# A change to a kernel

A Trainium2 kernel in Tile. Each change is traced through the code before it is run; then its result is given, and at the end why.

## The inputs

From the reference program:

~~~python
kernel_name = 'mk_xattn_seq_d2_seqx_r4_660aa7'
~~~

The reference program's inputs, by name, type and shape:

~~~text
x: float32 [16, 256, 256]
ctx_1024: float32 [16, 256, 256]
mask_BxS2_bf1: bool [16, 256]
L0_xattn_Wq: float32 [256, 256]
L0_xattn_Wk: float32 [256, 256]
L0_xattn_Wv: float32 [256, 256]
L0_xattn_Wo: float32 [256, 256]
L0_xattn_g_q: float32 [256]
L0_xattn_g_c: float32 [256]
L0_xattn_g_out: float32 [256]
L1_xattn_ln1_g: float32 [256]
L1_xattn_ln1_b: float32 [256]
L1_xattn_sa_wq: float32 [256, 256]
L1_xattn_sa_bq: float32 [256]
L1_xattn_sa_wk: float32 [256, 256]
L1_xattn_sa_bk: float32 [256]
L1_xattn_sa_wv: float32 [256, 256]
L1_xattn_sa_bv: float32 [256]
L1_xattn_sa_wo: float32 [256, 256]
L1_xattn_sa_bo: float32 [256]
L1_xattn_ln2_g: float32 [256]
L1_xattn_ln2_b: float32 [256]
L1_xattn_ca_wq: float32 [256, 256]
L1_xattn_ca_bq: float32 [256]
L1_xattn_ca_wk: float32 [256, 256]
L1_xattn_ca_bk: float32 [256]
L1_xattn_ca_wv: float32 [256, 256]
L1_xattn_ca_bv: float32 [256]
L1_xattn_ca_wo: float32 [256, 256]
L1_xattn_ca_bo: float32 [256]
L1_xattn_ln3_g: float32 [256]
L1_xattn_ln3_b: float32 [256]
L1_xattn_fc1_w: float32 [256, 1024]
L1_xattn_fc1_b: float32 [1024]
L1_xattn_fc2_w: float32 [1024, 256]
L1_xattn_fc2_b: float32 [256]
~~~

## The kernel

This version passes the check below. Parts that the changes do not touch are left out, as marked.

~~~python
from contextlib import ExitStack
import concourse.bass as bass
import concourse.tile as tile
from concourse import mybir
from concourse.masks import make_identity
from concourse._compat import with_exitstack
F32 = mybir.dt.float32
U8 = mybir.dt.uint8
I32 = mybir.dt.int32
AF = mybir.ActivationFunctionType
ALU = mybir.AluOpType
AX = mybir.AxisListType
P = 128
B, S, D = 16, 256, 256
H, HD = 16, 16
FF = 1024
NC = S // P
KC = D // P
NT = H // 4
SCALE = HD ** -0.5
EPS_RMS = 1e-6
EPS_LN = 1e-5
BIG = 2.0 ** 66
SUM_HIGH = 1e20
N_ATT = 3 * B
ORDER = [int(n) for n in "000001010102210210210121021012210101021212122222"]
Y_LIVE = 8
PT_LIVE = 6
(V_GQ, V_GC, V_G1, V_B1, V_G2, V_B2, V_G3, V_B3, V_FC1B, V_QK) = (
    0, 2, 4, 6, 8, 10, 12, 14, 16, 24,
)
NVEC = 32
(R_SAV, R_CAV, R_SAO, R_CAO, R_FC2, R_GOUT) = range(0, 6 * D, D)
NROW = 6 * D
SWAP = [(i // HD) * HD + (i + HD // 2) % HD for i in range(32)]
@with_exitstack
def xattn_kernel(
# ... lines 38 to 40 left out
    y: bass.AP,
    xt: bass.AP,
    yt: bass.AP,
    mask: bass.AP,
    w0: list,
    w0_o: bass.AP,
    sa: list,
    sa_o: bass.AP,
    ca: list,
    ca_o: bass.AP,
    fc1: bass.AP,
    fc2: bass.AP,
    vecs: bass.AP,
    rows: bass.AP,
# ... lines 55 to 57 left out
):
    nc = tc.nc
    const = ctx.enter_context(tc.tile_pool(name="const", bufs=1))
    small = ctx.enter_context(tc.tile_pool(name="small", bufs=4))
    work = tc.alloc_tile_pool(name="work", bufs=2)
    def ctile(shape, name, dtype=F32):
        return const.tile(shape, dtype, tag=name, name=name)
    ident = ctile([P, P], "ident")
    make_identity(nc, ident)
    cur = ctile([P, B * NC, D], "cur")
    def rows_of(b):
        return cur[:, NC * b : NC * b + NC, :]
    ys = {}
    xTs = {}
    yTs = {}
    def load_x(b):
        xTs[b] = work.tile([P, KC, S], F32, tag="xT", name=f"xT{b}", bufs=3)
        nc.sync.dma_start(out=xTs[b], in_=xt[b].rearrange("(k p) s -> p k s", p=P))
        nc.sync.dma_start(out=rows_of(b), in_=x[b].rearrange("(c p) d -> p c d", p=P))
    def load_y(b):
        yTs[b] = work.tile([P, KC, S], F32, tag="yT", name=f"yT{b}", bufs=Y_LIVE)
        nc.sync.dma_start(out=yTs[b], in_=yt[b].rearrange("(k p) s -> p k s", p=P))
        ys[b] = work.tile([P, NC, D], F32, tag="y", name=f"y{b}", bufs=3)
        nc.sync.dma_start(out=ys[b], in_=y[b].rearrange("(c p) d -> p c d", p=P))
    def load(b):
        load_x(b)
        load_y(b)
    def load_w(t, aps, eng):
        at = 0
        for a in aps:
            m = a.shape[1]
            eng.dma_start(out=t[:, :, at : at + m], in_=a.rearrange("(k p) n -> p k n", p=P))
            at += m
    vec = ctile([P, NVEC + 2], "vec")
    nc.scalar.dma_start(out=vec, in_=vecs)
    w0_sb = ctile([P, KC, 3 * D], "w0")
    load_w(w0_sb[:, :, : 2 * D], w0[:2], nc.scalar)
    load_x(0)
    load_y(0)
    mask_u8 = ctile([P, B * NC], "mask_u8", U8)
    w0o_sb = ctile([P, KC, D], "w0o")
    sa_sb = ctile([P, KC, 3 * D], "sa")
    sao_sb = ctile([P, KC, D], "sao")
    ca_sb = ctile([P, KC, 3 * D], "ca")
    cao_sb = ctile([P, KC, D], "cao")
    fc1_sb = ctile([P, KC, FF], "fc1")
    fc2_sb = ctile([P, FF // P, D], "fc2")
    nhalf = ctile([P, NC], "nhalf")
    nc.gpsimd.memset(nhalf, -0.5)
    turn_sb = ctile([P, 2 * S], "turn")
    cos_t, sin_t = turn_sb[:, 0:S], turn_sb[:, S : 2 * S]
    parity = [vec[:, NVEC + i : NVEC + i + 1] for i in range(2)]
    bias_sb = ctile([P, NROW], "bias")
    rope_sb = ctile([P, NC, 2, HD], "rope")
    seen = ctile([P, 2, 2 * H], "seen")
    nc.gpsimd.memset(seen, 0.0)
    dram = ctx.enter_context(tc.tile_pool(name="dram", bufs=2, space=bass.MemoryType.DRAM))
    vas = [ctile([P, NC, H, 32], f"va_{i}") for i in range(2)]
    psS = tc.alloc_tile_pool(name="psS", bufs=2, space=bass.MemoryType.PSUM)
    psA = tc.alloc_tile_pool(name="psA", bufs=1, space=bass.MemoryType.PSUM)
    psD = tc.alloc_tile_pool(name="psD", bufs=3, space=bass.MemoryType.PSUM)
    def dense_ps():
        return psD.tile([P, 512], F32, tag="d", name="d")
    mask01 = ctile([P, B * NC], "mask01")
    pads = []
    for i in range(2):
        pads.append([ctile([P, 32], f"pad{i}_{j}") for j in range(2)])
        nc.gpsimd.memset(pads[i][0], 0.0)
    zeros = work.tile([P, 512], F32, tag="inv", name="zeros")
    nc.gpsimd.memset(zeros, 0.0)
    qk_bias = ctile([P, 4, KC], "qk_bias")
    fb1 = ctile([P, FF // P], "fb1")
    def fold_bias(items):
        ps = dense_ps()
        for k in range(KC):
            for j, (t, at, vcol) in enumerate(items):
                nc.tensor.matmul(
                    ps[32 * j : 32 * j + 32, :D],
                    lhsT=vec[:, vcol + k : vcol + k + 1].to_broadcast([P, 32]),
                    rhs=t[:, k, at : at + D],
                    start=(k == 0), stop=(k == KC - 1), skip_group_check=True,
                )
        sb = work.tile([P, 2 * D], F32, tag="a", name="fold")
        nc.scalar.copy(sb[:, :D], ps[:, :D])
        hop = dram.tile([4, D], F32, tag="fold", name="fold_hop")
        nc.sync.dma_start(out=hop, in_=sb[0:P:32, :D])
        return hop
    def fold_back(hop):
        cols = small.tile([P, 4, KC], F32, tag="cols", name="cols")
        nc.sync.dma_start(
            out=cols.rearrange("p j t -> p (j t)"),
            in_=hop.rearrange("j (m p) -> p (j m)", p=P),
        )
        return cols
    qk_cols = vec[:, V_QK : V_QK + 8].rearrange("p (n t) -> p n t", t=KC)
    def fold_sa(cols):
        nc.vector.tensor_tensor(qk_bias[:, 0:2], cols[:, 0:2], qk_cols[:, 0:2], ALU.add)
    def fold_ca(cols):
        nc.vector.tensor_tensor(qk_bias[:, 2], cols[:, 0], qk_cols[:, 2], ALU.add)
        nc.vector.tensor_copy(qk_bias[:, 3], qk_cols[:, 3])
    def fold_fc1(cols):
        nc.vector.tensor_tensor(
            fb1.rearrange("p (j t) -> p j t", t=KC), cols,
            vec[:, V_FC1B : V_FC1B + FF // P].rearrange("p (j t) -> p j t", t=KC), ALU.add,
        )
    def fold_v():
        ps = dense_ps()
        for k in range(KC):
            for j in range(0, P, 32):
                nc.tensor.matmul(
                    ps[j : j + 32, :D],
                    lhsT=vec[:, V_B1 + k : V_B1 + k + 1].to_broadcast([P, 32]),
                    rhs=sa_sb[:, k, 2 * D : 3 * D],
                    start=(k == 0), stop=(k == KC - 1), skip_group_check=True,
                )
        row = bias_sb[:, R_SAV : R_SAV + D]
        nc.vector.tensor_tensor(row, ps[:, :D], row, ALU.add)
    def fold_gain(w, cols, vcol, chunks=range(KC), eng=nc.vector):
        for k in chunks:
            eng.tensor_scalar(
                w[:, k, cols], w[:, k, cols], vec[:, vcol + k : vcol + k + 1], None, ALU.mult
            )
    def inv_sqrt(src, eps, tag, r=None):
        if r is None:
            r = small.tile([P, NC], F32, tag=f"r_{tag}", name=f"r_{tag}")
        nc.gpsimd.tensor_scalar(r, src, eps, None, ALU.add)
        nc.gpsimd.tensor_tensor(r, r, nhalf, ALU.pow)
        return r
    def mean_squares(src, tag):
        ms = small.tile([P, NC], F32, tag=f"ms_{tag}", name=f"ms_{tag}")
        for c in range(NC):
            sq = work.tile([P, D], F32, tag="sq", name="sq", bufs=1)
            nc.vector.scalar_tensor_tensor(
                sq, src[:, c, :], 1.0 / D, src[:, c, :], ALU.mult, ALU.mult,
                accum_out=ms[:, c : c + 1],
            )
        return ms
    def ln_stats(src):
        st = small.tile([P, NC, 6], F32, tag="bst", name="bst")
        mv = small.tile([P, NC, 2], F32, tag="bmv", name="bmv")
        for c in range(NC):
            nc.vector.bn_stats(st[:, c, :], src[:, c, :])
            nc.vector.bn_aggr(mv[:, c, :], st[:, c, :])
        return mv, inv_sqrt(mv[:, :, 1], EPS_LN, "ln")
    def ln_apply(src, mv, r, pool):
        xn = pool.tile([P, NC, D], F32, tag="xn", name="xn")
        for c in range(NC):
            nc.vector.tensor_scalar(
                xn[:, c, :], src[:, c, :], mv[:, c, 0:1], r[:, c : c + 1],
                ALU.subtract, ALU.mult,
            )
        return xn
    def turned(src, name, pool, tag, bufs):
        ps = dense_ps()
        for c in range(NC):
            for k in range(KC):
                nc.tensor.transpose(
                    ps[:, k * S + c * P : k * S + (c + 1) * P],
                    src[:, c, k * P : (k + 1) * P], ident,
                )
        t = pool.tile([P, KC, S], F32, tag=tag, name=name, bufs=bufs)
        nc.scalar.copy(t.rearrange("p k s -> p (k s)"), ps)
        return t
    def add_bias(t, row):
        nc.gpsimd.tensor_tensor(
            t, t, bias_sb[:, row : row + D].unsqueeze(1).to_broadcast([P, NC, D]), ALU.add
        )
    def by_feature(src, w, at, ts=range(KC)):
        ps = dense_ps()
        for t in ts:
            for k in range(KC):
                for j in range(0, P, 32):
                    nc.tensor.matmul(
                        ps[j : j + 32, t * S : (t + 1) * S],
                        lhsT=w[:, k, at + t * P + j : at + t * P + j + 32], rhs=src[:, k, :],
                        start=(k == 0), stop=(k == KC - 1), skip_group_check=True,
                    )
        return ps.rearrange("p (t s) -> p t s", s=S)
    def by_token(src, w, at):
        ps = dense_ps()
        for c in range(NC):
            for k in range(KC):
                for j in range(0, P, 32):
                    nc.tensor.matmul(
                        ps[j : j + 32, c * D : (c + 1) * D],
                        lhsT=src[:, k, c * P + j : c * P + j + 32], rhs=w[:, k, at : at + D],
                        start=(k == 0), stop=(k == KC - 1), skip_group_check=True,
                    )
        return ps.rearrange("p (c d) -> p c d", d=D)
    class Att:
        def __init__(self, i):
            self.i = i
            self.layer = ORDER[i]
            self.b = ORDER[:i].count(self.layer)
            self.causal = self.layer == 1
            self.w = (w0_sb, sa_sb, ca_sb)[self.layer]
            self.w_o = (w0o_sb, sao_sb, cao_sb)[self.layer]
            self.x = rows_of(self.b)
            self.va = vas[i % 2]
            if self.causal:
                self.blocks = [[(0, 0)], [(0, 1), (1, 1)], [(1, 0)]]
                self.parts = [[(0, 0)], [(0, 1)], [(1, 1), (1, 0)]]
            else:
                self.blocks = [[(t, kc)] for t in range(KC) for kc in range(NC)]
                self.parts = self.blocks
            self.pts = {}
        def stats_x(self):
            self.pad = pads[self.b % 2]
            self.rx = self.pad[0][:, :NC]
            inv_sqrt(mean_squares(self.x, "x"), EPS_RMS, "x", self.rx)
        def stats_y(self):
            self.ry = inv_sqrt(mean_squares(ys.pop(self.b), "y"), EPS_RMS, "y")
            self.sy = small.tile([P, NC], F32, tag="sy", name="sy")
            nc.gpsimd.tensor_scalar(self.sy, self.ry, SCALE, 1.0, ALU.mult, ALU.mult)
        def stats(self):
            if self.layer == 0:
                self.stats_x()
                self.stats_y()
            else:
                self.mv, self.r = ln_stats(self.x)
        def spread(self):
            self.rq = work.tile([P, S], F32, tag="rq", name="rq")
            ps = psA.tile([P, 2, S], F32, tag="A", name="A").rearrange("p i s -> p (i s)")
            for c in range(NC):
                for j in range(0, P, 32):
                    nc.tensor.matmul(
                        ps[j : j + 32, c * P : (c + 1) * P],
                        lhsT=self.rx[:, c : c + 1].to_broadcast([P, 32]), rhs=ident,
                        start=True, stop=True, skip_group_check=True,
                    )
            nc.scalar.copy(self.rq, ps[:, :S])
        def send(self):
            if self.layer == 0 and self.i > 1:
                nc.vector.transpose(self.pad[1], self.pad[0])
                self.rq_hop = dram.tile([S], F32, tag="rq", name="rq_hop")
                for c in range(NC):
                    nc.sync.dma_start(
                        out=self.rq_hop[c * P : (c + 1) * P].rearrange("(g j) -> g j", j=32),
                        in_=self.pad[1][c:P:32],
                    )
        def receive(self):
            if self.layer == 0 and self.i > 1:
                self.rq = work.tile([P, S], F32, tag="rq", name="rq")
                nc.sync.dma_start(out=self.rq, in_=self.rq_hop.partition_broadcast(P))
        def norm(self):
            if self.layer > 0:
                self.xn = ln_apply(self.x, self.mv, self.r, work)
        def keep(self):
            if self.layer > 0:
                add_bias(self.x, R_SAO if self.layer == 1 else R_CAO)
        def turn(self):
            if self.layer == 0:
                self.hT = xTs.pop(self.b)
            else:
                self.hT = turned(self.xn, "hT", work, "hT", 2)
            self.kvT = self.hT if self.layer == 1 else yTs[self.b]
        def rotated(self, ps, n):
            bias = qk_bias[:, 2 * (self.layer - 1) + n, :]
            a = work.tile([P, KC, S], F32, tag="a", name="a")
            for t in range(KC):
# ... lines 318 to 320 left out
            u = work.tile([P, KC, S], F32, tag="u", name="u", bufs=1)
# ... lines 322 to 324 left out
            for t, table in ((a, cos_t), (u, sin_t)):
                nc.vector.tensor_tensor(
                    t, t, table.unsqueeze(1).to_broadcast([P, KC, S]), ALU.mult
                )
            return a, u
        def q(self):
            ps = by_feature(self.hT, self.w, 0)
            self.qm = work.tile([P, KC, 2, S], F32, tag="qm", name="qm", bufs=2)
            if self.layer == 0:
                rq = self.rq.unsqueeze(1).to_broadcast([P, KC, S])
                for i in range(2):
                    nc.vector.scalar_tensor_tensor(
# ... lines 337 to 339 left out
            a, u = self.rotated(ps, 0)
            nc.vector.tensor_tensor(a, a, u, ALU.add)
            for i in range(2):
                nc.vector.tensor_scalar(self.qm[:, :, i, :], a, parity[i], None, ALU.mult)
        def first_qk(self):
            self.qm = work.tile([P, KC, 2, S], F32, tag="qm", name="qm", bufs=2)
            self.kT = work.tile([P, KC, S], F32, tag="kT", name="kT", bufs=2)
# ... lines 347 to 356 left out
        def k(self):
            ps = by_feature(self.kvT, self.w, D)
            self.kT = work.tile([P, KC, S], F32, tag="kT", name="kT", bufs=2)
            if self.layer > 0:
                a, u = self.rotated(ps, 1)
                nc.vector.tensor_tensor(self.kT, a, u, ALU.add)
            else:
                nc.scalar.copy(self.kT, ps)
# ... lines 365 to 387 left out
        def scores(self, n):
# ... lines 389 to 393 left out
            pss = [psS.tile([P, 2, 512], F32, tag="S", name="S") for g in range(2)]
# ... lines 395 to 405 left out
            for ps in pss:
                pt = work.tile([P, 2, 512], F32, tag="pt", name="pt", bufs=PT_LIVE)
# ... lines 408 to 420 left out
        def values(self, n):
            for unit in self.parts[n]:
                self.value(*unit)
        def value(self, t, kc):
# ... lines 425 to 429 left out
            if first:
                self.av = psA.tile([P, 2, S], F32, tag="A", name="A")
# ... lines 432 to 439 left out
            if final and t == 0:
                self.av_sb = work.tile([P, KC, 2, S], F32, tag="av", name="av")
                self.sums = work.tile([P, 2, 2 * H], F32, tag="sums", name="sums")
                self.oT = work.tile([P, KC, S], F32, tag="oT", name="oT")
                self.hop = dram.tile([KC, 2, P, S], F32, tag="hop", name="hop")
                self.take(t, nc.scalar.copy)
        def take(self, t, copy):
            av = self.av_sb[:, t]
            copy(av, self.av)
            nc.sync.dma_start(out=self.hop[t].rearrange("i p q -> p i q"), in_=av)
        def end(self, copy=nc.vector.tensor_copy):
            self.take(1, copy)
            heads = self.hop.rearrange("t i (r e) q -> (t i r) e q", e=32)
            nc.sync.dma_start(
                out=self.sums[:, 0],
                in_=heads[:, HD, :].rearrange("g (a b) -> g a b", b=2 * H),
            )
            for t in range(KC):
                nc.sync.dma_start(out=self.oT[:, t], in_=heads[8 * t : 8 * t + 8, :HD])
        def invert(self, beside=lambda: None):
# ... lines 460 to 463 left out
            hop = dram.tile([KC, 8, S], F32, tag="inv", name="inv_hop")
# ... lines 465 to 468 left out
            self.inv = work.tile([P, KC, S], F32, tag="inv", name="inv")
# ... lines 470 to 473 left out
        def divide(self):
            nc.gpsimd.tensor_tensor(seen, seen, self.sums, ALU.add)
            nc.vector.tensor_tensor(self.oT, self.oT, self.inv, ALU.mult)
        def project(self):
            res = by_token(self.oT, self.w_o, 0)
            if self.layer == 0:
                self.s0 = work.tile([P, NC, D], F32, tag="s0", name="s0")
                nc.vector.tensor_tensor(self.s0, res, self.x, ALU.add)
                self.ro = inv_sqrt(mean_squares(self.s0, "o"), EPS_RMS, "o")
            else:
                nc.vector.tensor_tensor(self.x, res, self.x, ALU.add)
        def finish(self):
            if self.layer == 0:
                for c in range(NC):
                    nc.vector.scalar_tensor_tensor(
                        self.x[:, c, :], self.s0[:, c, :], self.ro[:, c : c + 1],
                        bias_sb[:, R_GOUT : R_GOUT + D], ALU.mult, ALU.mult,
                    )
    atts = {}
    def att(i):
        if 0 <= i < N_ATT:
            return atts.setdefault(i, Att(i))
        return None
    def do(i, *names):
        a = att(i)
        for name in names:
            if a is not None:
                getattr(a, name)()
# ... lines 502 to 505 left out
    def up_a(i, j):
        return fc1_sb[:, j, i * H1 : (i + 1) * H1]
    def down_b(j, l):
        return fc2_sb[:, 4 * j : 4 * j + 4, l * H2 : (l + 1) * H2]
    def combine():
        s1, s2, s4 = up_s
        t1, t2, t4 = down_t
        for o, a, b, op in (
            (s1, up_a(1, 0), up_a(1, 1), ALU.add),
            (s2, s1, up_a(0, 0), ALU.subtract),
            (up_a(1, 0), up_a(0, 0), up_a(1, 0), ALU.subtract),
            (s4, up_a(0, 1), s2, ALU.subtract),
            (t1, down_b(0, 1), down_b(0, 0), ALU.subtract),
            (t2, down_b(1, 1), t1, ALU.subtract),
            (down_b(0, 1), down_b(1, 1), down_b(0, 1), ALU.subtract),
            (t4, down_b(1, 0), t2, ALU.subtract),
        ):
            nc.gpsimd.tensor_tensor(o, a, b, op)
            yield
    class Mlp:
        def __init__(self, g, pool):
            self.g, self.pool = g, pool
            self.a = {}
            self.xs = [rows_of(2 * g + i) for i in range(2)]
        def stats(self):
            self.st = [ln_stats(x) for x in self.xs]
        def norm(self):
            self.xns = [ln_apply(x, *st, self.pool) for x, st in zip(self.xs, self.st)]
        def keep(self):
            for x in self.xs:
                add_bias(x, R_FC2)
        def turn(self, copy=nc.scalar.copy):
            self.hT = self.pool.tile([P, KC, 2, S], F32, tag="qm", name="hT3")
            for i, xn in enumerate(self.xns):
                ps = dense_ps()
                for c in range(NC):
                    for k in range(KC):
                        nc.tensor.transpose(
                            ps[:, k * S + c * P : k * S + (c + 1) * P],
                            xn[:, c, k * P : (k + 1) * P], ident,
                        )
                copy(self.hT[:, :, i, :], ps.rearrange("p (k s) -> p k s", s=S))
        def mix(self, tag="av"):
            b = self.hT
            if tag == "av":
                ts = self.pool.tile([P, 4, S], F32, tag=tag, name="ts")
                self.ts = [ts[:, i] for i in range(4)]
            else:
                pairs = [self.pool.tile([P, 2, S], F32, tag=tag, name="ts") for _ in range(2)]
# ... lines 555 to 561 left out
        def up_product(self, n, banks, a, b, first):
            for c in range(4):
                nc.tensor.matmul(
                    banks[c // 2][:, (c % 2) * S : (c % 2 + 1) * S],
                    lhsT=a[:, c * P : (c + 1) * P], rhs=b,
                    start=(first and c % 2 == 0), stop=True, skip_group_check=True,
                )
        def half(self, i, j, tag=None):
            if tag is not None:
                t = self.pool.tile([P, 4, S], F32, tag=tag, name=f"g{i}{j}")
                return [t[:, 0:2], t[:, 2:4]]
            if i == 0:
                return [
                    self.pool.tile([P, 2, S], F32, tag="yT", name=f"g{i}{j}", bufs=Y_LIVE)
                    for _ in range(2)
                ]
            t = self.pool.tile([P, 4, S], F32, tag="pt", name=f"g{i}{j}", bufs=PT_LIVE)
            return [t[:, 0:2], t[:, 2:4]]
        def keep_sum(self, i, j, banks):
            self.a[i, j] = self.half(i, j)
            for t, ps in zip(self.a[i, j], banks):
                nc.scalar.copy(t.rearrange("p c s -> p (c s)"), ps)
        def add_sum(self, i, j, banks):
            for t, ps in zip(self.a[i, j], banks):
                f = t.rearrange("p c s -> p (c s)")
                nc.vector.tensor_tensor(f, f, ps, ALU.add)
        def keep_or_add(self, i, j, banks):
            (self.add_sum if (i, j) in self.a else self.keep_sum)(i, j, banks)
        def gelu(self, i, j):
            banks = self.X if (i, j) == (0, 1) else None
            for c in range(4):
                t = self.a[i, j][c // 2][:, c % 2]
                src = t if banks is None else banks[c // 2][:, (c % 2) * S : (c % 2 + 1) * S]
                f = 4 * j + c
                nc.scalar.activation(t, src, AF.Gelu_apprx_tanh, bias=fb1[:, f : f + 1])
        def up(self, n):
            b, ts = self.hT, getattr(self, "ts", None)
            if n == 1:
                self.X = psS.tile([P, 2, 512], F32, tag="S", name="upX")
                self.X = [self.X[:, i] for i in range(2)]
                self.up_product(1, self.X, up_a(0, 0), b[:, 0, 0], True)
                self.keep_or_add(0, 0, self.X)
            elif n == 5:
                self.Z = psS.tile([P, 2, 512], F32, tag="S", name="upZ")
                self.Z = [self.Z[:, i] for i in range(2)]
                self.up_product(5, self.Z, up_s[0], ts[0], True)
                self.keep_sum(1, 1, self.Z)
            elif n == 6:
                self.up_product(6, self.X, up_s[1], ts[1], False)
                self.keep_sum(1, 0, self.X)
            elif n == 2:
                w = [dense_ps() for _ in range(2)]
                self.up_product(2, w, up_a(0, 1), b[:, 1, 0], True)
                self.keep_or_add(0, 0, w)
            elif n == 7:
# ... lines 617 to 624 left out
        def ups(self, *steps):
            for n in steps:
                if isinstance(n, tuple):
                    self.gelu(*n)
                else:
                    self.up(n)
        def sum_a(self, n, tags=(None, None)):
# ... lines 632 to 635 left out
            x, y, op = {
                1: (self.a[1, 0], self.a[1, 1], ALU.add),
                2: (self.s[1], self.a[0, 0], ALU.subtract),
                3: (self.a[0, 0], self.a[1, 0], ALU.subtract),
# ... lines 640 to 643 left out
        def down_product(self, ps, a, b, first):
            for c in range(NC):
                for f in range(4):
                    nc.tensor.matmul(
                        ps[:, c, :], lhsT=a[f // 2][:, f % 2, c * P : (c + 1) * P],
                        rhs=b[:, f, :], start=(first and c == 0 and f == 0), stop=True,
                        skip_group_check=True,
                    )
        def quarter(self, i, l):
            cols = slice(l * H2, (l + 1) * H2)
            return self.res[i][:, :, cols], self.xs[i][:, :, cols]
        def down(self, n):
            def bank(pool, tag):
                t = pool.tile([P, 512], F32, tag=tag, name=tag)
                return t[:, : NC * H2].rearrange("p (c d) -> p c d", d=H2)
            def begin(i, l, ps):
                res, x = self.quarter(i, l)
                nc.vector.tensor_tensor(res, ps, x, ALU.add)
            def end(i, l, ps):
                res, _ = self.quarter(i, l)
                nc.vector.tensor_tensor(res, res, ps, ALU.add)
            def store(i, l=None):
                cols = slice(0, D) if l is None else slice(l * H2, (l + 1) * H2)
                nc.sync.dma_start(
                    out=out[2 * self.g + i].rearrange("(c p) d -> p c d", p=P)[:, :, cols],
                    in_=self.res[i][:, :, cols],
                )
            last = self.g == B // 2 - 1
            if n == 1:
                self.res = [
                    self.pool.tile([P, NC, D], F32, tag="s0", name="res") for _ in range(2)
                ]
                if last:
                    self.X = psS.tile([P, 2, 512], F32, tag="S", name="downX")
                    self.X = self.X[:, 0, : NC * H2].rearrange("p (c d) -> p c d", d=H2)
                else:
                    self.X = bank(psA, "A")
                self.down_product(self.X, self.a[0, 0], down_b(0, 0), True)
                begin(0, 0, self.X)
            elif n == 5:
                self.Z = psS.tile([P, 2, 512], F32, tag="S", name="downZ")
                self.Z = self.Z[:, 0, : NC * H2].rearrange("p (c d) -> p c d", d=H2)
                self.down_product(self.Z, self.s[1], down_t[0], True)
                begin(1, 1, self.Z)
            elif n == 6:
                self.down_product(self.X, self.s[2], down_t[1], False)
                begin(0, 1, self.X)
            elif n == 2:
                w = bank(psD, "d")
                self.down_product(w, self.a[0, 1], down_b(1, 0), True)
                end(0, 0, w)
            elif n == 7:
# ... lines 696 to 703 left out
            elif n == 4:
                self.down_product(self.X, self.a[1, 1], down_t[2], False)
                begin(1, 0, self.X)
                store(1, 0 if last else None)
    rows_good = ctile([1, 1], "rows_good", I32)
    def count():
        good = small.tile([P, 1], F32, tag="good", name="good", bufs=1)
        nc.vector.tensor_scalar(seen, seen, SUM_HIGH, None, ALU.is_le)
        nc.vector.tensor_reduce(good, seen.rearrange("p a b -> p (a b)"), AX.X, ALU.min)
        ones = small.tile([P, 1], F32, tag="ones", name="ones", bufs=1)
        nc.vector.memset(ones, 1.0)
        return good, ones
    def check(good, ones):
        ps = dense_ps()
        nc.tensor.matmul(ps[:1, :1], lhsT=good, rhs=ones, start=True, stop=True)
        nc.vector.tensor_copy(rows_good, ps[:1, :1])
    mlps = [Mlp(g, work) for g in range(B // 2)]
    combined = combine()
    with tc.manual_schedule():
        idle = psS.tile([P, 2, 512], F32, tag="S", name="idle")[:, 0]
        for n in (512, 256):
            nc.tensor.matmul(idle[:, :n], lhsT=ident, rhs=zeros[:, :n], start=True, stop=True)
        fold_gain(w0_sb, slice(0, D), V_GQ)
        gate = dram.tile([1, 1], F32, tag="gate", name="gate", bufs=1)
        nc.sync.dma_start(out=gate, in_=w0_sb[0:1, KC - 1, 0:1])
        load_w(w0_sb[:, :, 2 * D :], w0[2:], nc.sync)
        nc.sync.dma_start(out=mask_u8, in_=mask)
        load(1)
        load_w(w0o_sb, [w0_o], nc.sync)
        load(2)
        do(0, "stats_x")
        fold_gain(w0_sb, slice(D, 2 * D), V_GC)
        do(0, "turn", "first_qk")
        fold_gain(w0_sb, slice(2 * D, 3 * D), V_GC)
        nc.vector.tensor_copy(mask01, mask_u8)
        for va in vas:
            nc.gpsimd.memset(va[:, :, :, HD:], 1.0)
        do(1, "stats", "turn")
        load(3)
        load_w(sa_sb, sa, nc.sync)
        kept = {}
        for j in range(N_ATT):
            slot = next(i for i in range(max(j - 1, 0), N_ATT + 1) if (ORDER + [0])[i] != 1)
            kept.setdefault(slot, []).append(j)
        pieces = [(ca_sb[:, :, j * D : (j + 1) * D], [ca[j]], nc.sync) for j in range(3)]
        pieces.append((cao_sb, [ca_o], nc.sync))
        for j in range(4):
            cols = slice(j * D, (j + 1) * D)
            pieces.append((fc1_sb[:, :, cols], [fc1[:, cols]], nc.sync))
        for j in range(4):
            pieces.append((fc2_sb[:, 2 * j : 2 * j + 2], [fc2[j * D : (j + 1) * D]], nc.sync))
        for i in range(N_ATT):
            a, last = att(i), att(i - 1)
            ahead = att(i + 3)
            if i > 1 and ahead is not None and ahead.layer == 0:
                load(ahead.b)
            finishing = i >= 3 and att(i - 3).layer == 0
            follows = (
                finishing and i + 2 < N_ATT
                and att(i + 2).layer == 1 and att(i + 2).b == att(i - 3).b
            )
            for n in range(len(a.blocks)):
                if n == 0 and a.causal and not finishing:
                    do(i + 2, "stats")
                a.scores(n)
                if n > 0:
                    a.values(n - 1)
                elif last is not None:
                    last.values(-1)
                final = len(a.blocks) - 1
                if n == 0:
                    if i == 0:
                        a.v()
                        do(1, "spread")
                    late = finishing and i + 2 < N_ATT and att(i + 2).layer == 0
                    if not follows and not late and (finishing or not a.causal):
                        do(i + 2, "stats")
                    do(i - 1, "end")
                    if late:
                        do(i + 2, "stats")
                    do(i - 3, "finish")
                    if follows:
                        do(i + 2, "stats")
                    if not finishing:
                        do(i + 2, "norm")
                    if i == N_ATT - 3:
                        mlps[0].stats()
                    if i == N_ATT - 2:
                        mlps[0].norm()
                    do(i - 2, "divide")
                    if i == N_ATT - 1:
                        mlps[0].turn(nc.vector.tensor_copy)
                        mlps[0].keep()
                    do(i + 1, "q")
                elif n == 1:
                    if a.causal:
                        do(i + 1, "k")
                    if last is not None:
                        last.invert(lambda: do(i + 2, "send"))
                    else:
                        do(i + 2, "send")
                    do(i + 2, "receive")
                    if not a.causal:
                        do(i + 1, "k")
                    if finishing:
                        do(i + 2, "norm")
                    for j in kept.get(i, ()):
                        att(j).keep()
                    if i == N_ATT - 1:
                        do(i - 2, "project")
                        mlps[1].norm()
                if n == final - 1:
                    do(i + 1, "v")
                    if i == N_ATT - 2:
                        mlps[1].stats()
                    if i == N_ATT - 1:
                        mlps[0].up(2)
                        mlps[0].mix("hT")
                if n == final:
                    if i == N_ATT - 1:
                        mlps[1].turn(nc.vector.tensor_copy)
                    else:
                        do(i - 2, "project")
                    do(i + 2, "turn")
                if i == 0 and n == 0:
                    load(4)
                    nc.sync.dma_start(out=bias_sb, in_=rows.partition_broadcast(P))
                    nc.sync.dma_start(out=turn_sb, in_=turn)
                if i == 0 and n == 3:
                    fold_v()
                if i == 1 and n == 0:
                    load_w(sao_sb, [sa_o], nc.sync)
                if i == 1 and n == 2:
                    nc.sync.dma_start(
                        out=rope_sb, in_=rope.rearrange("(c p) t d -> p c t d", p=P)
                    )
                if i == 1 and n == 3:
                    sa_hop = fold_bias([(sa_sb, 0, V_B1), (sa_sb, D, V_B1)] * 2)
                if i == 2 and n == 2:
                    sa_cols = fold_back(sa_hop)
                if i == 2 and n == 3:
                    fold_gain(sa_sb, slice(0, 3 * D), V_G1)
                if i == 3 and n == 3:
                    fold_sa(sa_cols)
                if i > 3 and n in (1, 2) and ahead is not None and ahead.layer > 0:
                    for piece in pieces[:1]:
                        load_w(*piece)
                    del pieces[:1]
                if i == 6 and n == 3:
                    ca_hop = fold_bias([(ca_sb, 0, V_B2)] * 4)
                if i == 8 and n == 2:
                    ca_cols = fold_back(ca_hop)
                    fold_gain(ca_sb, slice(0, D), V_G2)
                    fold_ca(ca_cols)
                if i == 11 and n == 3:
                    fc1_hop = fold_bias([(fc1_sb, j * D, V_B3) for j in range(4)])
                if i == 14 and n == 2:
                    fold_fc1(fold_back(fc1_hop))
                if i in (14, 15) and n == 1:
                    fold_gain(fc1_sb, slice(0, FF), V_G3, [i - 14], nc.gpsimd)
                if n == 1 and i > 15 and not a.causal:
                    next(combined, None)
        last = att(N_ATT - 1)
        last.values(-1)
        last.end(nc.scalar.copy)
        mlps[0].up(1)
        do(N_ATT - 2, "divide")
        mlps[0].ups(5, 6, (0, 0))
        do(N_ATT - 2, "project")
        mlps[1].mix()
# ... lines 874 to 876 left out
        for g in range(B // 2):
            this = mlps[g]
            ahead, next_but_one = (mlps[i] if i < B // 2 else None for i in (g + 1, g + 2))
            if g == 0:
                ahead.ups(2, 1)
            elif ahead is not None:
                ahead.up(1)
            if g == 0:
                last.divide()
            if ahead is not None:
                this.sum_a(1)
            if next_but_one is not None:
                next_but_one.stats()
            if ahead is not None:
                ahead.ups(5, 6)
                this.sum_a(2)
            if g == 0:
                ahead.gelu(0, 0)
                last.project()
            elif ahead is not None:
                ahead.ups(2, (0, 0))
            if ahead is not None:
                ahead.ups(7, (1, 1), 3, (1, 0), 4, (0, 1))
                this.sum_a(3)
            this.down(1)
            final = g == B // 2 - 2
            if next_but_one is not None:
                next_but_one.norm()
                next_but_one.keep()
            if final:
                ahead.sum_a(1, ("qm", "av"))
            this.down(5)
            if final:
                ahead.sum_a(2)
            this.down(6)
            this.sum_a(4)
            this.down(2)
            if next_but_one is not None:
                next_but_one.turn()
                next_but_one.mix()
            if final:
                ahead.sum_a(3)
            this.down(7)
            this.down(3)
# ... lines 921 to 925 left out
    tc.no_sync_barrier()
    work.release()
    psD.release()
    psA.release()
    psS.release()
    n_good = nc.values_load(rows_good[0:1, 0:1])
    with tc.If(n_good < P):
        with tc.tile_pool(name="gen", bufs=1) as gen, tc.tile_pool(
            name="gps", bufs=2, space=bass.MemoryType.PSUM
        ) as gps:
            hop = dram.tile([8 * P], F32, tag="qk_row", name="qk_hop", bufs=1)
            nc.sync.dma_start(
                out=hop.rearrange("(n p) -> p n", p=P),
                in_=qk_bias.rearrange("p n t -> p (n t)"),
            )
            qk_row = gen.tile([P, 4, D], F32, tag="qk_row", name="qk_row")
            nc.sync.dma_start(
                out=qk_row.rearrange("p n d -> p (n d)"), in_=hop.partition_broadcast(P)
            )
            shifted_layers(
                tc, gen, gps, small, x, y, cur, ident, mask01, nhalf, bias_sb, qk_row, rope_sb,
                w0_sb, w0o_sb, sa_sb, sao_sb, ca_sb, cao_sb,
            )
        with tc.tile_pool(name="late2", bufs=2) as late2, tc.tile_pool(
# ... lines 950 to 967 left out
def shifted_layers(
    tc, pool, psum, small, x, y, cur, ident, mask01, nhalf, bias_sb, qk_row, rope_sb,
    w0_sb, w0o_sb, sa_sb, sao_sb, ca_sb, cao_sb,
):
    nc = tc.nc
    def big_ps():
        return psum.tile([P, 2, 512], F32, tag="big", name="gbig", bufs=3)
    def bank_ps():
        return psum.tile([P, 512], F32, tag="bank", name="gbank", bufs=2)
    def wtile(shape, tag, bufs=1):
        return pool.tile(shape, F32, tag=tag, name=f"g_{tag}", bufs=bufs)
# ... lines 979 to 984 left out
    maskb = wtile([P, B * NC], "maskb")
    nc.vector.tensor_scalar(maskb, mask01, -1.0, BIG, ALU.add, ALU.mult)
    pad0 = wtile([P, NC, 2 * H, 32], "pad0")
    nc.vector.memset(pad0, 0.0)
# ... lines 989 to 999 left out
    def inv_sqrt(src, eps, tag):
        r = small.tile([P, NC], F32, tag=f"r_{tag}", name=f"r_{tag}")
        nc.gpsimd.tensor_scalar(r, src, eps, None, ALU.add)
        nc.gpsimd.tensor_tensor(r, r, nhalf, ALU.pow)
        return r
    def rms(src, tag):
        ms = small.tile([P, NC], F32, tag=f"ms_{tag}", name=f"ms_{tag}")
        for c in range(NC):
            sq = wtile([P, D], "sq")
            nc.vector.scalar_tensor_tensor(
                sq, src[:, c, :], 1.0 / D, src[:, c, :], ALU.mult, ALU.mult,
                accum_out=ms[:, c : c + 1],
            )
        return inv_sqrt(ms, EPS_RMS, tag)
    def layernorm(src):
        st = small.tile([P, NC, 6], F32, tag="bst", name="bst")
        mv = small.tile([P, NC, 2], F32, tag="bmv", name="bmv")
# ... lines 1017 to 1027 left out
    def turned(src, tag):
        ps = bank_ps()
        for c in range(NC):
            for k in range(KC):
                nc.tensor.transpose(
                    ps[:, k * S + c * P : k * S + (c + 1) * P],
                    src[:, c, k * P : (k + 1) * P], ident,
                )
        t = wtile([P, KC, S], tag)
        nc.scalar.copy(t.rearrange("p k s -> p (k s)"), ps)
        return t
    def project(qT, kT, w):
        qk = big_ps()
        v = bank_ps()
        for c in range(NC):
            tok = slice(c * P, (c + 1) * P)
            for o, src, cols in (
                (qk[:, c, :D], qT, slice(0, D)),
                (qk[:, c, D:], kT, slice(D, 2 * D)),
# ... lines 1047 to 1056 left out
        for cols, bias in ((slice(0, D), bias_q), (slice(D, 2 * D), bias_k)):
# ... lines 1058 to 1070 left out
    def attend(pad, v, causal, w_o):
# ... lines 1072 to 1164 left out
        ps = big_ps()
# ... lines 1166 to 1172 left out
        den = small.tile([P, NC, H], F32, tag="den", name="den")
# ... lines 1174 to 1193 left out
        xt = wtile([P, NC, D], "x")
        nc.sync.dma_start(out=xt, in_=x[b].rearrange("(c p) d -> p c d", p=P))
        yt = wtile([P, NC, D], "y")
# ... lines 1197 to 1222 left out
        at = cur[:, NC * b : NC * b + NC, :]
# ... lines 1224 to 1228 left out
        for n, (w, row_v, row_o, w_o) in enumerate(
            ((sa_sb, R_SAV, R_SAO, sao_sb), (ca_sb, R_CAV, R_CAO, cao_sb))
        ):
# ... lines 1232 to 1247 left out
def kernel(**inputs):
# ... lines 1249 to 1294 left out
    ap = {
        k[3:]: nc.dram_tensor(k, a.shape, mybir.dt.from_np(a.dtype), kind="ExternalInput").ap()
        for k, a in arrays.items()
    }
    out = nc.dram_tensor("out", (B, S, D), F32, kind="ExternalOutput").ap()
# ... lines 1300 to 1310 left out
~~~

## The check

Each version is built for the chip and then run in the instruction-level simulator with its race detector on. The run must end, and the outputs must be finite and agree with the reference within bounds. A version can fail by a data race, a semaphore race, a deadlock, NaN or inf, wrong values, a read of memory that it has not written, or a refusal by the build. The simulator fills memory that was never written with NaN and refuses most reads of bytes that still belong to an earlier tile. Tile gives a tile its slot at its first write; tiles of one tag take their slots in the order in which the code first writes them, while other ready work may be reordered; a deadlock over slots is found when the kernel is built. The race detector takes semaphore waits and drains, with what follows from them, as order. Queue order serves between TensorE's matmuls and transposes, except in the row-tile case below; on another engine it does not order a compute instruction's write after an earlier compute instruction's read, whatever the distance. It also counts as data races, when nothing orders them, two engines on one PSUM bank and 32-partition quadrant, reads included; two matmuls from different row tiles of one tiling mode into one bank and quadrant; and two Pool instructions in which different Q7 cores both read or both write the same 16 partitions, the cores being counted from each operand's start partition. A wait on an engine's compute instruction covers its earlier compute instructions. Most reads of SBUF or PSUM bytes last written under another tensor's name are refused, padding included.

## Change 1, to the kernel above

~~~diff
--- before.py
+++ after.py
@@ -70,18 +70,20 @@
     ys = {}
     xTs = {}
     yTs = {}
-    def load_x(b):
+    def batch(b):
         xTs[b] = work.tile([P, KC, S], F32, tag="xT", name=f"xT{b}", bufs=3)
-        nc.sync.dma_start(out=xTs[b], in_=xt[b].rearrange("(k p) s -> p k s", p=P))
-        nc.sync.dma_start(out=rows_of(b), in_=x[b].rearrange("(c p) d -> p c d", p=P))
-    def load_y(b):
         yTs[b] = work.tile([P, KC, S], F32, tag="yT", name=f"yT{b}", bufs=Y_LIVE)
-        nc.sync.dma_start(out=yTs[b], in_=yt[b].rearrange("(k p) s -> p k s", p=P))
         ys[b] = work.tile([P, NC, D], F32, tag="y", name=f"y{b}", bufs=3)
-        nc.sync.dma_start(out=ys[b], in_=y[b].rearrange("(c p) d -> p c d", p=P))
-    def load(b):
-        load_x(b)
-        load_y(b)
+        return [
+            (rows_of(b), x[b].rearrange("(c p) d -> p c d", p=P)),
+            (ys[b], y[b].rearrange("(c p) d -> p c d", p=P)),
+            (xTs[b], xt[b].rearrange("(k p) s -> p k s", p=P)),
+            (yTs[b], yt[b].rearrange("(k p) s -> p k s", p=P)),
+        ]
+    def load(b, order=(0, 1, 2, 3)):
+        pieces = batch(b)
+        for n in order:
+            nc.sync.dma_start(out=pieces[n][0], in_=pieces[n][1])
     def load_w(t, aps, eng):
         at = 0
         for a in aps:
@@ -92,8 +94,7 @@
     nc.scalar.dma_start(out=vec, in_=vecs)
     w0_sb = ctile([P, KC, 3 * D], "w0")
     load_w(w0_sb[:, :, : 2 * D], w0[:2], nc.scalar)
-    load_x(0)
-    load_y(0)
+    load(0, (2, 0, 3, 1))
     mask_u8 = ctile([P, B * NC], "mask_u8", U8)
     w0o_sb = ctile([P, KC, D], "w0o")
     sa_sb = ctile([P, KC, 3 * D], "sa")
@@ -150,28 +151,17 @@
         )
         return cols
     qk_cols = vec[:, V_QK : V_QK + 8].rearrange("p (n t) -> p n t", t=KC)
-    def fold_sa(cols):
-        nc.vector.tensor_tensor(qk_bias[:, 0:2], cols[:, 0:2], qk_cols[:, 0:2], ALU.add)
-    def fold_ca(cols):
-        nc.vector.tensor_tensor(qk_bias[:, 2], cols[:, 0], qk_cols[:, 2], ALU.add)
+    def fold_att(cols, row_v):
+        for n, j in ((0, 0), (1, 1), (2, 3)):
+            nc.vector.tensor_tensor(qk_bias[:, n], cols[:, j], qk_cols[:, n], ALU.add)
         nc.vector.tensor_copy(qk_bias[:, 3], qk_cols[:, 3])
+        row = bias_sb[:, R_SAV : R_SAV + D]
+        nc.vector.tensor_tensor(row, row_v, row, ALU.add)
     def fold_fc1(cols):
         nc.vector.tensor_tensor(
             fb1.rearrange("p (j t) -> p j t", t=KC), cols,
             vec[:, V_FC1B : V_FC1B + FF // P].rearrange("p (j t) -> p j t", t=KC), ALU.add,
         )
-    def fold_v():
-        ps = dense_ps()
-        for k in range(KC):
-            for j in range(0, P, 32):
-                nc.tensor.matmul(
-                    ps[j : j + 32, :D],
-                    lhsT=vec[:, V_B1 + k : V_B1 + k + 1].to_broadcast([P, 32]),
-                    rhs=sa_sb[:, k, 2 * D : 3 * D],
-                    start=(k == 0), stop=(k == KC - 1), skip_group_check=True,
-                )
-        row = bias_sb[:, R_SAV : R_SAV + D]
-        nc.vector.tensor_tensor(row, ps[:, :D], row, ALU.add)
     def fold_gain(w, cols, vcol, chunks=range(KC), eng=nc.vector):
         for k in chunks:
             eng.tensor_scalar(
@@ -721,7 +711,7 @@
     combined = combine()
     with tc.manual_schedule():
         idle = psS.tile([P, 2, 512], F32, tag="S", name="idle")[:, 0]
-        for n in (512, 256):
+        for n in (512, 384):
             nc.tensor.matmul(idle[:, :n], lhsT=ident, rhs=zeros[:, :n], start=True, stop=True)
         fold_gain(w0_sb, slice(0, D), V_GQ)
         gate = dram.tile([1, 1], F32, tag="gate", name="gate", bufs=1)
@@ -745,18 +735,23 @@
         for j in range(N_ATT):
             slot = next(i for i in range(max(j - 1, 0), N_ATT + 1) if (ORDER + [0])[i] != 1)
             kept.setdefault(slot, []).append(j)
-        pieces = [(ca_sb[:, :, j * D : (j + 1) * D], [ca[j]], nc.sync) for j in range(3)]
-        pieces.append((cao_sb, [ca_o], nc.sync))
+        due = [(ca_sb[:, :, j * D : (j + 1) * D], ca[j]) for j in (1, 2)] + [(cao_sb, ca_o)]
         for j in range(4):
             cols = slice(j * D, (j + 1) * D)
-            pieces.append((fc1_sb[:, :, cols], [fc1[:, cols]], nc.sync))
+            due.append((fc1_sb[:, :, cols], fc1[:, cols]))
         for j in range(4):
-            pieces.append((fc2_sb[:, 2 * j : 2 * j + 2], [fc2[j * D : (j + 1) * D]], nc.sync))
+            due.append((fc2_sb[:, 2 * j : 2 * j + 2], fc2[j * D : (j + 1) * D]))
+        due = [(t, w.rearrange("(k p) n -> p k n", p=P)) for t, w in due]
+        def load_next(i):
+            n = 2 if i > 1 and ahead is not None and ahead.layer == 0 else int(i > 2)
+            for t, w in due[:n]:
+                nc.sync.dma_start(out=t, in_=w)
+            del due[:n]
         for i in range(N_ATT):
             a, last = att(i), att(i - 1)
             ahead = att(i + 3)
             if i > 1 and ahead is not None and ahead.layer == 0:
-                load(ahead.b)
+                due[:0] = batch(ahead.b)
             finishing = i >= 3 and att(i - 3).layer == 0
             follows = (
                 finishing and i + 2 < N_ATT
@@ -779,6 +774,7 @@
                     if not follows and not late and (finishing or not a.causal):
                         do(i + 2, "stats")
                     do(i - 1, "end")
+                    load_next(i)
                     if late:
                         do(i + 2, "stats")
                     do(i - 3, "finish")
@@ -803,6 +799,7 @@
                     else:
                         do(i + 2, "send")
                     do(i + 2, "receive")
+                    load_next(i)
                     if not a.causal:
                         do(i + 1, "k")
                     if finishing:
@@ -829,8 +826,8 @@
                     load(4)
                     nc.sync.dma_start(out=bias_sb, in_=rows.partition_broadcast(P))
                     nc.sync.dma_start(out=turn_sb, in_=turn)
-                if i == 0 and n == 3:
-                    fold_v()
+                if i == 0 and n == 1:
+                    load_w(ca_sb, ca[:1], nc.sync)
                 if i == 1 and n == 0:
                     load_w(sao_sb, [sa_o], nc.sync)
                 if i == 1 and n == 2:
@@ -838,27 +835,25 @@
                         out=rope_sb, in_=rope.rearrange("(c p) t d -> p c t d", p=P)
                     )
                 if i == 1 and n == 3:
-                    sa_hop = fold_bias([(sa_sb, 0, V_B1), (sa_sb, D, V_B1)] * 2)
+                    att_hop = fold_bias(
+                        [(sa_sb, j * D, V_B1) for j in range(3)] + [(ca_sb, 0, V_B2)]
+                    )
                 if i == 2 and n == 2:
-                    sa_cols = fold_back(sa_hop)
+                    att_cols = fold_back(att_hop)
+                    row_v = ctile([P, D], "row_v")
+                    nc.sync.dma_start(out=row_v, in_=att_hop[2].partition_broadcast(P))
                 if i == 2 and n == 3:
                     fold_gain(sa_sb, slice(0, 3 * D), V_G1)
                 if i == 3 and n == 3:
-                    fold_sa(sa_cols)
-                if i > 3 and n in (1, 2) and ahead is not None and ahead.layer > 0:
-                    for piece in pieces[:1]:
-                        load_w(*piece)
-                    del pieces[:1]
-                if i == 6 and n == 3:
-                    ca_hop = fold_bias([(ca_sb, 0, V_B2)] * 4)
+                    fold_att(att_cols, row_v)
                 if i == 8 and n == 2:
-                    ca_cols = fold_back(ca_hop)
                     fold_gain(ca_sb, slice(0, D), V_G2)
-                    fold_ca(ca_cols)
                 if i == 11 and n == 3:
                     fc1_hop = fold_bias([(fc1_sb, j * D, V_B3) for j in range(4)])
+                if i == 12 and n == 1:
+                    fc1_cols = fold_back(fc1_hop)
                 if i == 14 and n == 2:
-                    fold_fc1(fold_back(fc1_hop))
+                    fold_fc1(fc1_cols)
                 if i in (14, 15) and n == 1:
                     fold_gain(fc1_sb, slice(0, FF), V_G3, [i - 14], nc.gpsimd)
                 if n == 1 and i > 15 and not a.causal:
~~~

### Trace

1. Hunks in order.
 - `load_x`/`load_y` become `batch(b)`, which makes the tiles of tags xT (3), yT (8) and y (3) and returns four pairs. `load(b, order)` issues them on sync.
 - `load(0, (2, 0, 3, 1))` replaces the two first loads.
 - `fold_sa`, `fold_ca` and `fold_v` become `fold_att(cols, row_v)`, touching qk_bias and bias_sb's R_SAV row. One psD bank use goes with `fold_v`.
 - The second idle matmul grows from 256 to 384 columns.
 - `pieces` becomes `due`, with `load_next(i)`. Batches go to its front instead of being loaded at once.
 - `load_next(i)` is called at n == 0 after "end" and at n == 1 after "receive".
 - ca's first block loads at i 0, n 1.
 - One `fold_bias` at i 1 takes four items, and a new const tile `row_v` is filled by DMA at i 2. `fold_att` runs at i 3. The fc1 `fold_back` moves to i 12.

2. Batch 0. Pieces are (0 x, 1 y, 2 xT, 3 yT). Order (2, 0, 3, 1) gives xT, x, yT, y, exactly the old order. Each pair keeps its rearrange: `(c p) d` for token tiles [P,2,256], `(k p) s` for feature tiles. Closed by the pairs in `batch`.

3. Do loads 1 to 4 in order x, y, xT, yT cause a slot cycle? y3 needs y0's slot and xT3 needs xT0's. Both stand at the same place in the code as before; only the order inside one load changes. The call that pops ys[0] is not printed (first_qk is partly left out), but nothing between y3 and yT3 on sync is consumed before att 3's own work, so moving y3 ahead of xT3 holds back nothing needed to free y0. For load(4) at the end of i 0, n 0: y1 was read by `do(1, "stats", "turn")`'s stats, and xT1 by `do(i + 1, "q")`, printed earlier in n 0. No cycle.

4. Which iterations insert batches? ORDER has layer 0 at 0-4, 6, 8, 10, 14, 17, 20, 24, 27, 32, 34, 36. So the insertions fall at i = 3, 5, 7, 11, 14, 17, 21, 24, 29, 31, 33 for b = 5 to 15. At i 2, ahead is att 5 with layer 1, so n = int(2 > 2) = 0. At i 3, n 0: due[:2] is x5 and y5; at n 1: xT5 and yT5. Every inserted batch is emptied within its own iteration, since both block counts (3 and 4) have n 0 and n 1.

5. Are those loads ahead of their readers? Att i+3 has its stats at iteration i+1, via `do(i + 2, "stats")`, turn at the end of i+1 and q at i+2. At i 3: x5, y5 issue at i 3, n 0, and att 6's stats come at i 4. At i 33: b 15 is written in i 33 and read by att 36's stats in i 34. Tile adds the waits, and the name of each tile is the same for writer and reader.

6. Slots for delayed batches. yT8 (i 11, n 1) needs yT0, whose last reader is att 11 (layer 2, b 0): k at i 10, n 1 and v at i 10. yT12 (i 24) needs yT4, read by att 22. yT15 (i 33) needs yT7, read by att 30 at i 29. xT15 needs xT12, read by q of att 27 at i 26. y5 needs y2, read by stats at i 0. The releases all lie earlier in the code, and the writes moved later, never earlier. The Mlp's yT-tag halves are written at i 47 and after, behind yT15.

7. Does placing loads behind `end`'s DMAs or `receive` on sync close a loop? Those DMAs wait for av copies and hop writes already issued, and none waits on a load following it. Every wait points backwards in the code, so sync drains.

8. Weights from `due`: ca1, ca2, cao, fc1 0-3, fc2 0-3. i 4: ca1, ca2. i 6: cao, fc1_0. i 8: fc1_1, fc1_2. i 9: fc1_3, fc2_0. i 10: fc2_1, fc2_2. i 12: fc2_3. Readers: k of att 11 at i 10 (ca1 present), project of att 11 at i 13 (cao present), fc1's `fold_bias` at i 11, n 3 (all fc1 present), `combined` from i 16 (fc2 present). Shapes: fc2_sb[:, 2j:2j+2] is [P,2,256] against 256 rows rearranged to [P,2,256]; fc1 columns [P,2,256]. They match. `load_next` reads `ahead` from the enclosing function, set before each call, None guarded; from i 13 on non-batch trips slice an empty list.

9. ca block 0: `load_w(ca_sb, ca[:1], nc.sync)` writes columns 0:256 at i 0, n 1. `fold_bias` at i 1, n 3 reads ca_sb columns 0:256, and the gain at i 8 comes afterwards. sa_sb was loaded before the loop and its gain comes at i 2, n 3, after the fold. So all four products use ungained weights, as before.

10. Fold layout. j = 0, 1, 2 are sa q, k, v with V_B1; j = 3 is ca q with V_B2. `fold_att` pairs (0,0), (1,1), (2,3) and copies column 3: q/k of sa, then ca q, then ca k without fold. Same values. `row_v` takes `att_hop[2]`, the sa v row, the same sum that `fold_v` formed in PSUM. The operands of the new add are SBUF tiles [P,256] starting at partition 0, legal on VectorE.

11. Is `row_v` read only after the hop is written? The chain is matmul, scalar copy, sync write of hop, sync read by broadcast. The Trainium skill says that DMAs on one queue are not ordered without the completion semaphore; Tile tracks the DRAM tile and puts in that wait, just as `fold_back` on the same hop needs. Integer indexing of a DRAM tile occurs in `self.hop[t]`, and a one-dimensional `partition_broadcast` in `receive`.

12. Is R_SAV folded too late? It moved from i 0 to i 3, n 3. The first layer 1 attention is att 5, with q, k and v all issued in iteration 4. v's body is not printed, but it cannot run earlier than that call. `finish` of att 0 at i 3, n 0 reads only R_GOUT. qk_bias is first read by att 5's q at i 4. On time.

13. fc1: cols read back at i 12, used at i 14, n 2; the hop is from i 11, n 3 (att 11 has four blocks). The cols tag has 4 slots and now two uses. The fold tag has two uses.

14. Idle matmul: 384 columns of a [P,512] zeros tile into a 512-column bank, on the same engine and row tile as the first. In bounds and nobody reads it.

15. Space: row_v adds 1024 bytes. Printed const tiles come to about 92,000 bytes, plus six combine buffers (declarations left out, 2048 each by their operands) for about 104,300. Work: xT 6144, yT 16384, y 6144, inv 4096, a 4096, sq 1024, xn 4096, hT 4096, rq 2048, u 2048, qm 8192, kT 4096, pt 24576, av 8192, sums 512, oT 4096, s0 4096 = 103,936. Small is near 2,100. The sum is about 210,400; adding 1024 gives about 211,400 against 212,992 (the skill's roughly 208 KiB usable). It fits by about 1.5 KB; unseen tiles leave some doubt.

16. Weighing. No ordering, value or slot fault appears. The riskiest new access is the `row_v` broadcast with the late R_SAV add; it closes on `if i == 3 and n == 3: fold_att(att_cols, row_v)` standing before att 5's projections in iteration 4. The remaining risk is the SBUF margin. The forecast is a pass.

Verdict before the run: it passes the check (chance of passing: 86 in 100).

### Result

The version passed the check. It also gave the right result on a Trainium2 chip.

## Why change 1 passed

A near version deadlocked:

~~~text
DeadlockException: Deadlock detected!
Tile sq_843 (needed by I-844, InstTensorScalarPtr from kernel.py::180) is waiting for a slot of tag 'sq' (without tag= or offset=, a tile's tag is its name) of pool 'work' (bufs=1); all of that tag's slots are held by row_v_802.
Tile A_923 (needed by I-924, InstMatmult from kernel.py::424) is waiting for a slot of tag 'A' (without tag= or offset=, a tile's tag is its name) of pool 'psA' (bufs=1); all of that tag's slots are held by A_814.
If the tiles on a line above must be live at the same time, raise bufs= for their tag or give some of them another tag.
  line 1295, in kernel: with tile.TileContext(nc) as tc:
~~~

From that version to this one:

~~~diff
--- before.py
+++ after.py
@@ -841,5 +841,5 @@
                 if i == 2 and n == 2:
                     att_cols = fold_back(att_hop)
-                    row_v = work.tile([P, D], F32, tag="sq", name="row_v", bufs=1)
+                    row_v = ctile([P, D], "row_v")
                     nc.sync.dma_start(out=row_v, in_=att_hop[2].partition_broadcast(P))
                 if i == 2 and n == 3:
~~~

The version holds because the new broadcast row has a slot of its own. `row_v` is first written at i 2, n 2 and last read by `fold_att(att_cols, row_v)` at i 3, n 3. Between the two, `do(i - 2, "project")` at i 2, n 3 runs att 0's projection, which calls `mean_squares(self.s0, "o")` and writes an `sq` tile. With `row_v = ctile([P, D], "row_v")` the row sits in pool `const` under its own tag, so that write waits for nothing of `row_v`.

The near version put the row in `work` with `tag="sq"`, `bufs=1`. Its message says `sq_843` waits while the only slot is held by `row_v_802`; the caller is likely that projection. The slot is freed by a VectorE read that the code issues later, so the queue blocks itself. The wait of `A_923` on `A_814` likely follows from it. The deciding rules are the one under "The check", that tiles of a tag take slots at first write, in code order, and the code order that `tc.manual_schedule()` fixes on VectorE. The message names the tag, its `bufs=1` and the holder.

The values hold too: `fold_att` precedes att 5's `q`, `k` and `v` in iteration 4, and both `sa_sb` and ca's first block are folded before their gains. The run on the chip also gave the right result.

The trace in hindsight. The outcome was right. Steps 10 to 12 and 15 decided it: `row_v` is written and read in order, and the bytes fit; the sums come to about 92,000, 103,936 and about 211,400 against about 208 KiB. The trace treated the row as a const tile but did not test its lifetime against a shared slot, the risk the near version exposed.

False: step 8, "`combined` from i 16". The guard is `i > 15 and not a.causal`, and att 16 is layer 1, so the first call is at i 17; the check still closes.

Step 3 rested on the partly unprinted `first_qk`, step 12 on the unprinted `v`, step 15 on unprinted tiles. The pass settles two of those doubts for this version: no slot deadlock, the space enough.

To carry over. When a change makes a tile live across several iterations, list every later first write under its tag before its last read; with `bufs=1`, one such write ahead of that read on the reader's own engine deadlocks the build where `tc.manual_schedule()` fixes that engine's order.
